# A change to a kernel

A Trainium2 kernel in raw Bass. Each change is traced through the code before it is run; then its result is given, and at the end why.

## The inputs

From the reference program:

~~~python
kernel_name = 'mk_lm_tower_d1_tok_ids768_r4_e337ef'
~~~

The reference program's inputs, by name, type and shape:

~~~text
x: int32 [2, 2048]
L0_tok_tok_table: float32 [50257, 192]
L0_tok_pos_table: float32 [16, 192]
L0_tok_carry_W: float32 [192, 192]
L0_attn_w_qkv: float32 [192, 576]
L0_attn_w_out: float32 [192, 192]
L0_ffn_v_w: float32 [192]
L0_ffn_v_b: float32 []
L0_ffn_gate_w: float32 [192, 8]
L0_ffn_gate_b: float32 [8]
L0_ffn_w1: float32 [8, 192, 768]
L0_ffn_b1: float32 [8, 768]
L0_ffn_w2: float32 [8, 768, 192]
L0_ffn_b2: float32 [8, 192]
L0_ffn_out_w: float32 [2, 192]
L0_ffn_out_b: float32 [192]
L0_ffn_bk_scale: float32 [192]
~~~

## The kernel

This version passes the check below. Parts that the changes do not touch are left out, as marked.

~~~python
import numpy as np
import concourse.bass as bass
from concourse import mybir
from contextlib import ExitStack
F32 = mybir.dt.float32
BF16 = mybir.dt.bfloat16
I32 = mybir.dt.int32
U32 = mybir.dt.uint32
ALU = mybir.AluOpType
ACT = mybir.ActivationFunctionType
AX = mybir.AxisListType
P = 128
B, S, C = 2, 2048, 192
H, D = 12, 16
E, F = 8, 768
N = B * S
CB = C - P
TB = S // P
NT = B * TB
CT = 4
CW = CT * P
NCH = N // CW
QC = S // CW
# ... lines 24 to 27 left out
ET = (2 * N + E * (P - 1)) // P
# ... lines 29 to 31 left out
FEAT_CLAMP = 10.0
# ... lines 33 to 36 left out
class Tally:
    def __init__(self, sem, base=0):
        self.sem, self.base, self.n = sem, base, 0
    def add(self, ins, k=1):
        ins.then_inc(self.sem, k)
        self.n += k
        return self.base + self.n
def ds(start, n):
    return bass.ds(start, n)
def hold(eng, sem, value):
    eng.wait_ge(sem, value)
    eng.nop(nofuse=True)
# ... lines 49 to 52 left out
        sb = lambda name, shape, dt=F32: ctx.enter_context(nc.sbuf_tensor(name, shape, dt))
        ps = lambda name, shape, dt=F32: ctx.enter_context(nc.psum_tensor(name, shape, dt))
        sem = lambda name: ctx.enter_context(nc.semaphore(name))
# ... lines 56 to 69 left out
        xa, xb = sb("x1_t_a", [P, CW]), sb("x1_t_b", [CB, CW])
# ... lines 71 to 75 left out
        loaded = sem("a_loaded")
        ids_in = sem("a_ids_in")
        gathered = [sem("a_gathered0"), sem("a_gathered1")]
# ... lines 79 to 88 left out
        xt_ready = sem("a_xt_ready")
# ... lines 90 to 99 left out
            def _(sp):
                sp.dma_start(idx[:], x.rearrange("b (p c) -> p b c", c=TB)).then_inc(ids_in, 16)
                for dst, src in ((ct_a[:], carry_t[0:P]), (ct_b[:], carry_t[P:C]), (prt_a[:], pos_rev_t[0:P]),
                                 (prt_b[:], pos_rev_t[P:C]), (wqk_a[:], w_qkv[0:P, 0:2 * C]),
                                 (wqk_b[:], w_qkv[P:C, 0:2 * C])):
                    sp.dma_start(dst, src).then_inc(loaded, 16)
                sp.dma_start(prow[:].rearrange("p c n -> p (c n)"),
                             pos_rev.rearrange("(a c) n -> a (c n)", a=1).to_broadcast([P, TB * C])).then_inc(loaded, 16)
                with sp.Fori(0, NCH) as i:
                    for m in range(3):
                        sp.wait_ge(piece1, 3 * i + m + 1)
                        sp.wait_ge(piece2, 3 * i + m + 1)
                        sp.wait_ge(piece3, 3 * i + m + 1)
                        sp.dma_start(g.qk_parts[:, P * m:P * (m + 1), ds(i * CW, CW)].rearrange("t p n -> p t n"),
                                     parts[:, m]).then_inc(stored, 16)
                    hold(sp, stored, 48 * i + 48)
# ... lines 116 to 237 left out
def attention(nc, g):
# ... lines 239 to 241 left out
    with ExitStack() as ctx:
        sb = lambda name, shape, dt=F32: ctx.enter_context(nc.sbuf_tensor(name, shape, dt))
        ps = lambda name, shape, dt=F32: ctx.enter_context(nc.psum_tensor(name, shape, dt))
        sem = lambda name: ctx.enter_context(nc.semaphore(name))
# ... lines 246 to 260 left out
        ones_made = sem("b_ones_made")
# ... lines 262 to 293 left out
        with nc.Block() as block:
            @block.sync
            def _(sp):
                load_k(sp, 0)
                load_q(sp, 0)
                load_q(sp, 1)
                load_k(sp, 1)
                load_q(sp, 2)
                load_q(sp, 3)
                with sp.Fori(1, NG - 1) as gg:
                    for r in range(QC):
                        sp.wait_ge(turn_done, gg * QC + r - 3)
                        load_q(sp, gg * QC + r)
                    load_k(sp, gg + 1)
                for r in range(QC):
                    sp.wait_ge(turn_done, (NG - 1) * QC + r - 3)
                    load_q(sp, (NG - 1) * QC + r)
# ... lines 311 to 334 left out
            def _(pe):
# ... lines 336 to 343 left out
                def sweep(i, kt, half):
                    h, t = kt // CT, kt % CT
                    pe.wait_ge(sweep_slots, i * SWEEP + 2 * kt + half + 1)
                    for c in range(2):
                        k0 = half * HALF + c * CW
                        ins = nc.tensor.matmul(ps_sweep[half][:, c * CW:(c + 1) * CW],
# ... lines 350 to 353 left out
                def mix(i, kt):
# ... lines 355 to 358 left out
                    for h in range(HG):
                        ins = nc.tensor.matmul(ps_out[32 * h:32 * (h + 1), :], vcur[:, kt, h, :], probs[:, kt % 2, h, :],
# ... lines 361 to 411 left out
            def _(act):
# ... lines 413 to 431 left out
            def _(dve):
# ... lines 433 to 445 left out
                def cut_max(i):
                    chain = Tally(neg_chain, i * 3)
# ... lines 448 to 488 left out
def mix_heads_and_gate(nc, g, w_out, gate_rows, gate_bias, w1, b1, w2, b2_rows):
    with ExitStack() as ctx:
        sb = lambda name, shape, dt=F32: ctx.enter_context(nc.sbuf_tensor(name, shape, dt))
        ps = lambda name, shape, dt=F32: ctx.enter_context(nc.psum_tensor(name, shape, dt))
        sem = lambda name: ctx.enter_context(nc.semaphore(name))
# ... lines 494 to 501 left out
        xa, xb = sb("x2_t_a", [P, CW]), sb("x2_t_b", [CB, CW])
# ... lines 503 to 506 left out
        loaded, weights_in = sem("c_loaded"), sem("c_weights_in")
        zeroed, zeros_made, sums_zeroed = sem("c_zeroed"), sem("c_zeros_made"), sem("c_sums_zeroed")
        heads_ready, mixed_out = sem("c_heads_ready"), sem("c_mixed_out")
        chained, var_ready, sd_ready = sem("c_chain"), sem("c_var_ready"), sem("c_sd_ready")
        x2_ready, turned, xt_ready = sem("c_x2_ready"), sem("c_turned"), sem("c_xt_ready")
        gated, gate_read, x2_stored = sem("c_gated"), sem("c_gate_read"), sem("c_x2_stored")
        with nc.Block() as block:
            @block.sync
            def _(sp):
# ... lines 516 to 523 left out
                sp.dma_start(g.w1_a[:], w1[:, 0:P, :].rearrange("e k f -> k e f")).then_inc(weights_in, 16)
                sp.dma_start(g.w1_b[0:CB], w1[:, P:C, :].rearrange("e k f -> k e f")).then_inc(weights_in, 16)
                sp.dma_start(g.w1_b[CB:CB + 1], b1.rearrange("(a e) f -> a e f", a=1)).then_inc(weights_in, 16)
                for e in range(E):
                    sp.dma_start(g.w2[:, e], w2[e].rearrange("(j k) n -> k j n", k=P)).then_inc(weights_in, 16)
                sp.wait_ge(zeros_made, 1)
                sp.dma_start(g.sums[0:N].rearrange("(t p) n -> p t n", p=P),
                             zeros[:].unsqueeze(1).to_broadcast([P, NT, C])).then_inc(sums_zeroed, 16)
                sp.dma_start(g.sums[N:N + P], zeros[:]).then_inc(sums_zeroed, 16)
                sp.dma_start(g.x2_rows[N:N + P], zeros[:]).then_inc(sums_zeroed, 16)
                with sp.Fori(0, NCH) as i:
                    sp.wait_ge(x2_ready, i + 1)
                    sp.dma_start(g.x2_rows[ds(i * CW, CW)].rearrange("(t p) n -> p t n", p=P), x2[:]).then_inc(x2_stored, 16)
                    hold(sp, x2_stored, 16 * i + 16)
                sp.wait_ge(sums_zeroed, 48)
                sp.wait_ge(weights_in, 16 * (4 + E))
            @block.gpsimd
            def _(pool):
                pool.memset(wo[:], 0.0).then_inc(zeroed, 1)
                pool.memset(zeros[:], 0.0).then_inc(zeros_made, 1)
            @block.scalar
            def _(act):
                with act.Fori(0, NCH) as i:
                    act.wait_ge(mixed_out, i)
                    nc.scalar.activation(heads[:], g.mixed[:, ds((i // QC) * HGS, HGS), ds((i % QC) * CW, CW)],
                                         ACT.Copy).then_inc(heads_ready, 1)
                    act.wait_ge(var_ready, i + 1)
                    nc.scalar.activation(sd[:], ve[:], ACT.Sqrt).then_inc(sd_ready, 1)
                    act.wait_ge(turned, i + 1)
                    act.wait_ge(gated, i)
                    nc.scalar.activation(xa[:], ps_ta[:], ACT.Copy).then_inc(xt_ready, 1)
                    nc.scalar.activation(xb[:], ps_tb[:], ACT.Copy).then_inc(xt_ready, 1)
            @block.tensor
            def _(pe):
                pe.wait_ge(loaded, 16 * 7)
                with pe.Fori(0, NCH) as i:
                    pe.wait_ge(heads_ready, i + 1)
                    pe.wait_ge(x2_ready, i)
                    for j in range(CT):
                        for a in range(HGS):
                            last = nc.tensor.matmul(ps_o[j // 2][:, (j % 2) * C:(j % 2 + 1) * C],
                                                    heads[:, a, j * P:(j + 1) * P], wo[:, a, :],
                                                    start=(a == 0), stop=(a == HGS - 1))
                    last.then_inc(mixed_out, 1)
                    pe.wait_ge(x2_ready, i + 1)
                    for j in range(CT):
                        nc.tensor.transpose(ps_ta[:, j * P:(j + 1) * P], x2[:, j, 0:P], g.ident[:])
                        last = nc.tensor.transpose(ps_tb[:, j * P:(j + 1) * P], x2[:, j, P:C], g.ident[:])
                    last.then_inc(turned, 1)
                    pe.wait_ge(xt_ready, 2 * i + 2)
                    pe.wait_ge(gate_read, i)
                    for j in range(CT):
                        dst = ps_l[:, j * (E + 1):(j + 1) * (E + 1)]
                        nc.tensor.matmul(dst, xa[:, j * P:(j + 1) * P], gw_a[:], start=True, stop=False)
                        last = nc.tensor.matmul(dst, xb[:, j * P:(j + 1) * P], gw_b[:], start=False, stop=True)
                    last.then_inc(gated, 1)
            @block.vector
            def _(dve):
                per_turn = 2 + 2 * CT + 1 + CT - 1
                with dve.Fori(0, NCH) as i:
                    chain = Tally(chained, i * per_turn)
# ... lines 585 to 588 left out
                    hold(dve, chain.sem, n)
# ... lines 590 to 592 left out
                    hold(dve, chain.sem, n)
                    for j in range(CT):
                        n = chain.add(nc.vector.bn_aggr(mv[:, j, :], stats[:, j, :]))
                    dve.wait_ge(chain.sem, n)
# ... lines 597 to 599 left out
                    dve.wait_ge(chain.sem, n)
                    dve.wait_ge(turned, i)
                    dve.wait_ge(x2_stored, 16 * i)
                    for j in range(CT):
                        ins = nc.vector.tensor_scalar(x2[:, j, :], g.h[:, ds(CT * i + j, 1), :]
# ... lines 605 to 608 left out
                        else:
                            ins.then_inc(x2_ready, 1)
                    assert chain.n == per_turn
                    dve.wait_ge(gated, i + 1)
                    dve.wait_ge(loaded, 16 * 7)
                    nc.vector.tensor_tensor(g.logits[:, ds(CT * i, CT), :],
                                            ps_l[:].rearrange("p (j n) -> p j n", j=CT),
                                            gb[:].unsqueeze(1).to_broadcast([P, CT, E + 1]), ALU.add).then_inc(gate_read, 1)
class Chain:
    def __init__(self, eng, sem):
        self.eng, self.sem, self.n = eng, sem, 0
    def step(self, ins):
        ins.then_inc(self.sem, 1)
        self.n += 1
        self.eng.wait_ge(self.sem, self.n)
def route(nc, g):
    with ExitStack() as ctx:
        sb = lambda name, shape, dt=F32: ctx.enter_context(nc.sbuf_tensor(name, shape, dt))
        ps = lambda name, shape, dt=F32: ctx.enter_context(nc.psum_tensor(name, shape, dt))
        sem = lambda name: ctx.enter_context(nc.semaphore(name))
# ... lines 629 to 636 left out
        before = sb("r_before", [P, P])
# ... lines 638 to 663 left out
        with nc.Block() as block:
            @block.gpsimd
            def _(pool):
                pool.iota(iota[:], [[1, P]], base=0, channel_multiplier=0,
                          allow_small_or_imprecise_dtypes=True).then_inc(const, 1)
                pool.iota(prefer[:], [[-1, E]], base=E, channel_multiplier=0,
                          allow_small_or_imprecise_dtypes=True).then_inc(const, 1)
                pool.iota(ids1[:], [[P, NT]], base=1, channel_multiplier=1,
                          allow_small_or_imprecise_dtypes=True).then_inc(const, 1)
                pool.iota(dummy[:], [[1, 1]], base=N + 1, channel_multiplier=1,
                          allow_small_or_imprecise_dtypes=True).then_inc(const, 1)
                pool.memset(before[:], 1.0).then_inc(const, 1)
                pool.memset(ones[:], 1.0).then_inc(const, 1)
                pool.memset(go_on[:], 1.0).then_inc(const, 1)
                pool.wait_ge(const, 7)
                pool.affine_select(out=before[:], in_=before[:], compare_op=ALU.is_gt, fill=0.0, base=0,
                                   pattern=[[1, P]], channel_multiplier=-1).then_inc(const, 1)
                pool.memset(go_on[:, :, 0:1], 0.0).then_inc(const, 1)
            @block.scalar
            def _(act):
                act.wait_ge(shifted, 1)
                nc.scalar.activation(ex[:], pr[:], ACT.Exp).then_inc(exped, 1)
            @block.tensor
            def _(pe):
                pe.wait_ge(const, 9)
                pe.wait_ge(picked, 1)
                mask = by_expert[:].rearrange("p e t -> p (e t)")
                nc.tensor.matmul(ps_rank[:], before[:], mask, start=True, stop=True)
                nc.tensor.matmul(ps_total[:], ones[:], mask, start=True, stop=True).then_inc(ranked, 1)
                def place(t, first=False, last=False):
                    for k in range(2):
                        pe.wait_ge(hot_ready, 2 * t + k + 1)
                        nc.tensor.matmul(ps_slots[:], hot[k][:], what[k][:].rearrange("p a j -> p (a j)"),
                                         start=(first and k == 0), stop=(last and k == 1)).then_inc(hot_slots, 1)
                place(0, first=True)
                with pe.Fori(1, NT - 1) as t:
                    place(t)
                place(NT - 1, last=True)
            @block.vector
            def _(dve):
# ... lines 704 to 708 left out
                v.tensor_tensor(pr[:], lg, wide(m[:]), ALU.subtract).then_inc(shifted, 1)
# ... lines 710 to 755 left out
                with dve.Fori(0, NT) as t:
                    for k in range(2):
# ... lines 758 to 761 left out
                        v.tensor_scalar(what[k][:, 1, :], iota[:, 0:ET], at, top[k][:, ds(t, 1)],
                                        ALU.is_equal, ALU.mult).then_inc(hot_ready, 1)
                dve.wait_ge(hot_slots, 2 + 2 * NT)
                c.step(v.tensor_copy(idf[:], ps_slots[:, 0:ET]))
                c.step(v.tensor_copy(g.slot_weight[:], ps_slots[:, ET:2 * ET]))
# ... lines 767 to 904 stand in the diff
        flip = sb("s_flip", [P, P])
        mats = sb("s_mats", [HI, P, 3, 5])
        w = sb("s_w", [HI, 2])
        num, nd = sb("s_num", [HI, 5]), sb("s_nd", [HI, 5])
        sq, norm, rnorm = sb("s_sq", [HI, 2]), sb("s_norm", [HI, 1]), sb("s_rnorm", [HI, 1])
        carry = sb("s_carry", [HI, 2, P])
        back = sb("s_back", [P, 2, B])
        win = sb("s_w_in", [P, 2, L])
        d = sb("s_d", [P, 2, TB, L])
        sqw, qw = sb("s_sq_wide", [P, 2, L]), sb("s_q_wide", [P, L])
        z = sb("s_z", [P, 2, B, TB])
# ... lines 916 to 931 stand in the diff
            @block.gpsimd
            def _(pool):
                pool.memset(flip[:], 0.0).then_inc(const, 1)
                pool.wait_ge(const, 1)
                pool.affine_select(out=flip[:], in_=flip[:], compare_op=ALU.not_equal, fill=1.0, base=-(P - 1),
                                   pattern=[[1, P]], channel_multiplier=1).then_inc(const, 1)
            @block.tensor
            def _(pe):
                pe.wait_ge(const, 2)
                pe.wait_ge(maps_made, 1)
                for s in range(2):
                    for col in range(2):
                        for ri in range(2):
                            q = (s * 2 + col) * 2 + ri
                            src = y[:, TB + s, ri, col, :]
# ... lines 947 to 959 stand in the diff
                c = Chain(dve, chained)
                logit = g.logits[:, :, E].rearrange("p (b c) -> p b c", b=B)
                for lanes, src in ((a[:, 0:B, :], logit), (a[:, B:L, :], logit[:, :, ::-1])):
                    c.step(v.tensor_scalar(lanes, src, V_MAX, -V_MAX, ALU.min, ALU.max))
# ... lines 964 to 967 left out
                for s in range(TB):
# ... lines 969 to 971 left out
                    c.step(v.tensor_tensor(t[:], t[:], y[:, s], ALU.subtract))
                    c.step(v.tensor_tensor(y[:, s + 2, 0], t[:, 0], y[:, s + 1, 1], ALU.add))
                    ins = v.tensor_tensor(y[:, s + 2, 1], t[:, 1], y[:, s + 1, 0], ALU.subtract)
                    if s < TB - 1:
# ... lines 976 to 986 stand in the diff
                    at = lambda s, col, ri: ps_m[lane, ((s * 2 + col) * 2 + ri) * P:((s * 2 + col) * 2 + ri + 1) * P]
                    for s, e0 in ((0, 0), (1, 3)):
                        for ri in range(2):
                            c.step(v.tensor_copy(mats[lane, :, 0, e0 + ri], at(s, 0, ri)))
                            c.step(v.tensor_copy(mats[lane, :, 1, e0 + ri], at(s, 1, ri)))
                        c.step(v.tensor_scalar(mats[lane, :, 2, e0], at(s, 1, 1), -1.0, None, ALU.mult))
# ... lines 993 to 1002 stand in the diff
                    m = chain.add(v.scalar_tensor_tensor(out=nd[:], in0=of(2), scalar=w[:, 1:2], in1=num[:], op0=ALU.mult, op1=ALU.add))
                    dve.wait_ge(chained, m)
                    m = chain.add(v.tensor_tensor_reduce(sq[:], nd[:, 3:5], nd[:, 3:5], 1.0, 0.0, ALU.mult, ALU.add, norm[:]))
                    dve.wait_ge(chained, m)
                    m = chain.add(v.reciprocal(rnorm[:], norm[:]))
                    dve.wait_ge(chained, m)
                    m = chain.add(v.tensor_tensor_reduce(sq[:], nd[:, 0:2], nd[:, 3:5], rnorm[:, 0:1], 0.0, ALU.mult, ALU.add, w[:, 0:1]))
                    dve.wait_ge(chained, m)
                    m = chain.add(v.tensor_tensor_reduce(sq[:], nd[:, 1:3], nd[:, 3:5], rnorm[:, 0:1], 0.0, ALU.mult, ALU.add, w[:, 1:2]))
# ... lines 1012 to 1058 stand in the diff
        part = ctx.enter_context(nc.sbuf_tensor("f_sums", [P, NCH, CT, C], F32))
        sums_in = [sem(f"f_sums_in{i}") for i in range(NCH)]
        done, stored = sem("f_done"), sem("f_stored")
        with nc.Block() as block:
            @block.sync
            def _(sp):
                for i in range(NCH):
                    sp.dma_start(part[:, i], g.sums[i * CW:(i + 1) * CW].rearrange("(t p) n -> p t n", p=P)).then_inc(sums_in[i], 16)
                for i in range(NCH):
                    b, c0 = i // QC, (i % QC) * CT
                    sp.wait_ge(done, i + 1)
                    sp.dma_start(out[b].rearrange("(p c) n -> p c n", c=TB)[:, c0:c0 + CT, :],
                                 g.h[:, i * CT:(i + 1) * CT, :]).then_inc(stored, 16)
                sp.wait_ge(stored, 16 * NCH)
            @block.vector
            def _(dve):
                for i in range(NCH):
                    dve.wait_ge(sums_in[i], 16)
                    hc = g.h[:, i * CT:(i + 1) * CT, :]
                    nc.vector.tensor_tensor(hc, hc, part[:, i], ALU.add).then_inc(done, 1)
def build(nc, x, tok_table, pos_rev, pos_rev_t, carry_t, w_qkv, w_out, gate_rows, gate_bias, w1, b1, w2, b2_rows,
# ... lines 1080 to 1082 left out
    g.x2_rows = nc.dram_tensor("x2_rows", [N + P, C], F32)
    g.sums = nc.dram_tensor("expert_sums", [N + P, C], F32)
    with ExitStack() as keep:
        sb = lambda ctx, name, shape, dt=F32: ctx.enter_context(nc.sbuf_tensor(name, shape, dt))
        g.ident = sb(keep, "ident", [P, P])
        g.h = sb(keep, "h", [P, NT, C])
        g.logits = sb(keep, "logits", [P, NT, E + 1])
        g.expert_of = sb(keep, "expert_of", [P, ET], I32)
        g.slot_token = sb(keep, "slot_token", [P, ET], I32)
        g.slot_weight = sb(keep, "slot_weight", [P, ET])
# ... lines 1093 to 1095 left out
            g.v = sb(attn, "v_all", [P, NT, C])
            embed_and_project(nc, g, x, tok_table, pos_rev, pos_rev_t, carry_t, w_qkv)
            attention(nc, g)
        g.b2 = sb(keep, "b2_all", [P, E, C])
        g.w1_a, g.w1_b = sb(keep, "w1_a", [P, E, F]), sb(keep, "w1_b", [CB + 1, E, F])
# ... lines 1101 to 1108 stand in the diff
    import concourse.bacc as _bacc
    from concourse import mybir as _mybir
    from concourse.bass_utils import run_bass_kernel_spmd as _run
    I = {k: _np.asarray(v) for k, v in inputs.items()}
    pos = I["L0_tok_pos_table"][::-1]
# ... lines 1114 to 1139 left out
~~~

## The check

Each version is built for the chip and then run in the instruction-level simulator with its race detector on. The run must end, and the outputs must be finite and agree with the reference within bounds. A version can fail by a data race, a semaphore race, a deadlock, NaN or inf, wrong values, a read of memory that it has not written, or a refusal by the build. The simulator fills memory that was never written with NaN and refuses most reads of bytes that still belong to an earlier tile.

## Change 1, to the kernel above

~~~diff
--- before.py
+++ after.py
@@ -767,138 +767,20 @@
                 c.step(v.tensor_scalar(unused[:], idf[:], 0.0, dummy[:, 0:1], ALU.is_equal, ALU.mult))
                 c.step(v.tensor_tensor(idf[:], idf[:], unused[:], ALU.add))
                 c.step(v.tensor_scalar(g.slot_token[:], idf[:], -1.0, None, ALU.add))
-def experts(nc, g):
+def experts_and_spectrum(nc, g, out_rows):
+    FT = F // P
+    L = 2 * B
+    HI = 32 + B
+    CARRY_STEPS = 3
+    CARRY_END = (P - 1) // CARRY_STEPS + 1
+    CARRY_END -= (CARRY_END + 1) % 2
+    RUN = CARRY_END + 3
+    RUN_STEPS = 2
+    RUN_END = RUN + TB // RUN_STEPS
+    ADD_TILES = 2
     with ExitStack() as ctx:
         sb = lambda name, shape, dt=F32: ctx.enter_context(nc.sbuf_tensor(name, shape, dt))
-        ps = lambda name, shape, dt=F32: ctx.enter_context(nc.psum_tensor(name, shape, dt))
         sem = lambda name: ctx.enter_context(nc.semaphore(name))
-        FT = F // P
-        ids_in, ids_out = sb("e_ids_gather", [P, 1], I32), sb("e_ids_scatter", [P, 1], I32)
-        xg = sb("e_x", [P, C])
-        xa, xb = sb("e_x_t_a", [P, P]), sb("e_x_t_b", [CB + 1, P])
-        hid, hid_t = sb("e_hidden", [P, F]), sb("e_hidden_t", [P, F])
-        y = sb("e_y", [P, C])
-        yw = sb("e_y_weighted", [P, C])
-        ps_x = ps("ps_x", [P, 2 * P])
-        ps_h = ps("ps_h", [P, 1024])
-        ps_ht = ps("ps_ht", [P, 1024])
-        ps_y = ps("ps_y", [P, C])
-        ones_made = sem("e_ones")
-        id1, id2 = sem("e_ids_gather_ready"), sem("e_ids_scatter_ready")
-        gathered, x_turned, xt_ready = sem("e_gathered"), sem("e_x_turned"), sem("e_xt_ready")
-        hidden, gelu_done, h_turned, ht_ready = sem("e_hidden_done"), sem("e_gelu"), sem("e_h_turned"), sem("e_ht_ready")
-        y_done, y_ready, yw_ready, added = sem("e_y_done"), sem("e_y_ready"), sem("e_yw_ready"), sem("e_added")
-        with nc.Block() as block:
-            @block.gpsimd
-            def _(pool):
-                pool.memset(xb[CB:CB + 1, :], 1.0).then_inc(ones_made, 1)
-                pool.wait_ge(ones_made, 1)
-                def gather(j):
-                    pool.wait_ge(x_turned, j)
-                    pool.tensor_copy(ids_in[:], g.slot_token[:, ds(j, 1)]).then_inc(id1, 1)
-                    hold(pool, id1, j + 1)
-                    pool.indirect_dma_start(out=xg[:], out_offset=None, in_=g.x2_rows[:],
-                                            in_offset=bass.IndirectOffsetOnAxis(ap=ids_in[:, 0:1], axis=0)
-                                            ).then_inc(gathered, 16)
-                def add(j):
-                    pool.wait_ge(added, 16 * j)
-                    pool.tensor_copy(ids_out[:], g.slot_token[:, ds(j, 1)]).then_inc(id2, 1)
-                    pool.wait_ge(id2, j + 1)
-                    hold(pool, yw_ready, j + 1)
-                    pool.indirect_dma_start(out=g.sums[:], in_=yw[:], in_offset=None,
-                                            out_offset=bass.IndirectOffsetOnAxis(ap=ids_out[:, 0:1], axis=0),
-                                            compute_op=ALU.add).then_inc(added, 16)
-                gather(0)
-                gather(1)
-                with pool.Fori(0, ET - 2) as j:
-                    gather(j + 2)
-                    add(j)
-                add(ET - 2)
-                add(ET - 1)
-                pool.wait_ge(added, 16 * ET)
-            @block.tensor
-            def _(pe):
-                def turn_x(j):
-                    pe.wait_ge(gathered, 16 * j + 16)
-                    pe.wait_ge(xt_ready, 2 * j)
-                    nc.tensor.transpose(ps_x[:, 0:P], xg[:, 0:P], g.ident[:])
-                    nc.tensor.transpose(ps_x[0:CB, P:2 * P], xg[:, P:C], g.ident[:]).then_inc(x_turned, 1)
-                def up(j, e):
-                    pe.wait_ge(xt_ready, 2 * j + 2)
-                    pe.wait_ge(gelu_done, j)
-                    for c0, c1 in ((0, 512), (512, F)):
-                        nc.tensor.matmul(ps_h[:, c0:c1], xa[:], g.w1_a[:, ds(e, 1), c0:c1].rearrange("p a n -> p (a n)"),
-                                         start=True, stop=False)
-                        last = nc.tensor.matmul(ps_h[:, c0:c1], xb[:],
-                                                g.w1_b[:, ds(e, 1), c0:c1].rearrange("p a n -> p (a n)"),
-                                                start=False, stop=True)
-                    last.then_inc(hidden, 1)
-                def turn_h(j):
-                    pe.wait_ge(gelu_done, j + 1)
-                    pe.wait_ge(ht_ready, j)
-                    for k in range(FT):
-                        last = nc.tensor.transpose(ps_ht[:, k * P:(k + 1) * P], hid[:, k * P:(k + 1) * P], g.ident[:])
-                    last.then_inc(h_turned, 1)
-                def down(j, e):
-                    pe.wait_ge(ht_ready, j + 1)
-                    pe.wait_ge(y_ready, j)
-                    for k in range(FT):
-                        last = nc.tensor.matmul(ps_y[:], hid_t[:, k * P:(k + 1) * P],
-                                                g.w2[:, ds(e, 1), k, :].rearrange("p a n -> p (a n)"),
-                                                start=(k == 0), stop=(k == FT - 1))
-                    last.then_inc(y_done, 1)
-                expert = lambda j: pe.value_load(g.expert_of[0:1, ds(j, 1)], min_val=0, max_val=E - 1)
-                pe.wait_ge(ones_made, 1)
-                turn_x(0)
-                up(0, expert(0))
-                turn_x(1)
-                turn_h(0)
-                with pe.Fori(1, ET - 1) as j:
-                    up(j, expert(j))
-                    turn_x(j + 1)
-                    down(j - 1, expert(j - 1))
-                    turn_h(j)
-                up(ET - 1, expert(ET - 1))
-                down(ET - 2, expert(ET - 2))
-                turn_h(ET - 1)
-                down(ET - 1, expert(ET - 1))
-            @block.scalar
-            def _(act):
-                def copy_x(j):
-                    act.wait_ge(x_turned, j + 1)
-                    act.wait_ge(hidden, j)
-                    nc.scalar.activation(xa[:], ps_x[:, 0:P], ACT.Copy).then_inc(xt_ready, 1)
-                    nc.scalar.activation(xb[0:CB, :], ps_x[0:CB, P:2 * P], ACT.Copy).then_inc(xt_ready, 1)
-                def gelu(j):
-                    act.wait_ge(hidden, j + 1)
-                    act.wait_ge(h_turned, j)
-                    nc.scalar.activation(hid[:], ps_h[:, 0:F], ACT.Gelu_apprx_tanh).then_inc(gelu_done, 1)
-                copy_x(0)
-                with act.Fori(0, ET - 1) as j:
-                    gelu(j)
-                    copy_x(j + 1)
-                gelu(ET - 1)
-            @block.vector
-            def _(dve):
-                with dve.Fori(0, ET) as j:
-                    dve.wait_ge(h_turned, j + 1)
-                    dve.wait_ge(y_done, j)
-                    nc.vector.tensor_copy(hid_t[:], ps_ht[:, 0:F]).then_inc(ht_ready, 1)
-                    e = dve.value_load(g.expert_of[0:1, ds(j, 1)], min_val=0, max_val=E - 1)
-                    dve.wait_ge(y_done, j + 1)
-                    dve.wait_ge(yw_ready, j)
-                    nc.vector.tensor_tensor(y[:], ps_y[:], g.b2[:, ds(e, 1), :].rearrange("p a n -> p (a n)"),
-                                            ALU.add).then_inc(y_ready, 1)
-                    dve.wait_ge(y_ready, j + 1)
-                    dve.wait_ge(added, 16 * j)
-                    nc.vector.tensor_scalar(yw[:], y[:], g.slot_weight[:, ds(j, 1)], None, ALU.mult).then_inc(yw_ready, 1)
-def spectral(nc, g, out_rows):
-    with ExitStack() as ctx:
-        sb = lambda name, shape, dt=F32: ctx.enter_context(nc.sbuf_tensor(name, shape, dt))
-        ps = lambda name, shape, dt=F32: ctx.enter_context(nc.psum_tensor(name, shape, dt))
-        sem = lambda name: ctx.enter_context(nc.semaphore(name))
-        L = 2 * B
-        HI = 32 + B
         a = sb("s_a", [P, L, TB])
         y = sb("s_y", [P, TB + 2, 2, 2, L])
         t = sb("s_t", [P, 2, 2, L])
@@ -916,16 +798,13 @@
         z2, zn = sb("s_z_sq", [P, 2, B, TB]), sb("s_z_norm", [P, B, TB])
         rows = sb("s_rows", [P, 4, C])
         rows_s = sb("s_rows_scaled", [P, 3, C])
-        ps_m = ps("ps_mats", [HI, 1024])
-        ps_w, ps_wb = ps("ps_carry", [P, 2, B]), ps("ps_carry_back", [P, 2, B])
-        ps_f = ps("ps_flip", [P, 2 * B])
         const, loaded = sem("s_const"), sem("s_loaded")
         chained = sem("s_chain")
         maps_made, maps_turned, carried, carry_back, back_read, flipped = (
             sem("s_maps_made"), sem("s_maps_turned"), sem("s_carried"), sem("s_carry_back"), sem("s_back_read"),
             sem("s_flipped"))
         finished = sem("s_finished")
-        with nc.Block() as block:
+        with nc.psum_tensor("ps_mats", [HI, 1024], F32) as ps_m, nc.Block() as block:
             @block.sync
             def _(sp):
                 sp.dma_start(rows[:].rearrange("p a n -> p (a n)"), out_rows.to_broadcast([P, 4 * C])).then_inc(loaded, 16)
@@ -947,13 +826,6 @@
                             nc.tensor.matmul(ps_m[0:B, q * P:(q + 1) * P], src[:, 0:B], g.ident[:], start=True, stop=True)
                             last = nc.tensor.matmul(ps_m[32:32 + B, q * P:(q + 1) * P], src[:, B:L], flip[:], start=True, stop=True)
                 last.then_inc(maps_turned, 1)
-                pe.wait_ge(carried, 1)
-                for ri in range(2):
-                    nc.tensor.matmul(ps_w[:, ri, :], carry[0:B, ri, :], g.ident[0:B, 0:B], start=True, stop=True)
-                    last = nc.tensor.matmul(ps_wb[:, ri, :], carry[32:32 + B, ri, :], g.ident[32:32 + B, 32:32 + B], start=True, stop=True)
-                last.then_inc(carry_back, 1)
-                pe.wait_ge(back_read, 1)
-                nc.tensor.matmul(ps_f[:], flip[:], back[:].rearrange("p r b -> p (r b)"), start=True, stop=True).then_inc(flipped, 1)
             @block.vector
             def _(dve):
                 v = nc.vector
@@ -976,11 +848,14 @@
                         c.step(ins)
                     else:
                         ins.then_inc(maps_made, 1)
-                c.step(v.memset(mats[:], 1.0))
                 c.step(v.memset(w[:], 0.0))
                 c.step(v.memset(num[:], 1.0))
                 c.step(v.memset(nd[:], 1.0))
+                c.step(v.memset(mats[:], 1.0))
                 c.step(v.memset(carry[:], 0.0))
+                dve.wait_ge(loaded, 16)
+                c.step(v.tensor_tensor(rows_s[:], rows[:, 0:3], rows[:, 3:4].to_broadcast([P, 3, C]), ALU.mult))
+                c.step(v.tensor_tensor(g.b2[:], g.b2[:], rows_s[:, 2:3].to_broadcast([P, E, C]), ALU.add))
                 dve.wait_ge(maps_turned, 1)
                 for p0 in (0, 32):
                     lane = slice(p0, p0 + B)
@@ -993,10 +868,157 @@
                         c.step(v.tensor_copy(mats[lane, :, 2, e0 + 1], at(s, 1, 0)))
                     for k in range(3):
                         c.step(v.tensor_scalar(mats[lane, :, k, 2], mats[lane, :, k, 0], -1.0, None, ALU.mult))
-                per_turn = 7
-                base = c.n
-                with dve.Fori(0, P - 1) as n:
-                    chain = Tally(chained, base + n * per_turn)
+                g.chained_to = c.n
+        ids_in = [sb(f"e_ids_gather{r}", [P, 1], I32) for r in range(2)]
+        ids_out = [sb(f"e_ids_scatter{r}", [P, 1], I32) for r in range(2)]
+        xg = [sb(f"e_x{r}", [P, C]) for r in range(2)]
+        xa, xb = sb("e_x_t_a", [P, P]), sb("e_x_t_b", [CB + 1, P])
+        hid, hid_t = sb("e_hidden", [P, F]), sb("e_hidden_t", [P, F])
+        yt = sb("e_y", [P, C])
+        yw = sb("e_y_weighted", [P, C])
+        ps = lambda name, shape, dt=F32: ctx.enter_context(nc.psum_tensor(name, shape, dt))
+        ps_x = ps("ps_x", [P, 2 * P])
+        ps_h = ps("ps_h", [P, 1024])
+        ps_ht = ps("ps_ht", [P, 1024])
+        ps_y = ps("ps_y", [P, C])
+        ps_c = ps("ps_carry", [P, 3, 2 * B])
+        ones_made = sem("e_ones")
+        id1, id2 = sem("e_ids_gather_ready"), sem("e_ids_scatter_ready")
+        gathered = [sem(f"e_gathered{r}") for r in range(2)]
+        x_turned, xt_ready = sem("e_x_turned"), sem("e_xt_ready")
+        hidden, gelu_done, h_turned, ht_ready = sem("e_hidden_done"), sem("e_gelu"), sem("e_h_turned"), sem("e_ht_ready")
+        y_done, y_ready, yw_ready, added = sem("e_y_done"), sem("e_y_ready"), sem("e_yw_ready"), sem("e_added")
+        with nc.Block() as block:
+            @block.gpsimd
+            def _(pool):
+                pool.memset(xb[CB:CB + 1, :], 1.0).then_inc(ones_made, 1)
+                pool.wait_ge(ones_made, 1)
+                def gather(j, r):
+                    if not isinstance(j, int) or j >= 2:
+                        pool.wait_ge(x_turned, j - 1)
+                    pool.tensor_copy(ids_in[r][:], g.slot_token[:, ds(j, 1)]).then_inc(id1, 1)
+                    hold(pool, id1, j + 1)
+                    pool.indirect_dma_start(out=xg[r][:], out_offset=None, in_=g.x2_rows[:],
+                                            in_offset=bass.IndirectOffsetOnAxis(ap=ids_in[r][:, 0:1], axis=0)
+                                            ).then_inc(gathered[r], 16)
+                def add(j, r):
+                    pool.wait_ge(added, 16 * j)
+                    pool.tensor_copy(ids_out[r][:], g.slot_token[:, ds(j, 1)]).then_inc(id2, 1)
+                    pool.wait_ge(id2, j + 1)
+                    hold(pool, yw_ready, j + 1)
+                    pool.indirect_dma_start(out=g.sums[:], in_=yw[:], in_offset=None,
+                                            out_offset=bass.IndirectOffsetOnAxis(ap=ids_out[r][:, 0:1], axis=0),
+                                            compute_op=ALU.add).then_inc(added, 16)
+                for j in range(3):
+                    gather(j, j % 2)
+                with pool.Fori(0, (ET - 3) // 2) as k:
+                    for r in range(2):
+                        j = k * 2 + 1 + r
+                        gather(j + 2, (1 + r) % 2)
+                        add(j - 1, r)
+                for j in range(ET - 3, ET):
+                    add(j, j % 2)
+                pool.wait_ge(added, 16 * ET)
+            @block.tensor
+            def _(pe):
+                def turn_x(j, r):
+                    pe.wait_ge(gathered[r], (j - r) * 8 + 16)
+                    pe.wait_ge(xt_ready, 2 * j)
+                    nc.tensor.transpose(ps_x[:, 0:P], xg[r][:, 0:P], g.ident[:])
+                    nc.tensor.transpose(ps_x[0:CB, P:2 * P], xg[r][:, P:C], g.ident[:]).then_inc(x_turned, 1)
+                def up(j):
+                    e = pe.value_load(g.expert_of[0:1, ds(j, 1)], min_val=0, max_val=E - 1)
+                    pe.wait_ge(xt_ready, 2 * j + 2)
+                    pe.wait_ge(gelu_done, j)
+                    for c0, c1 in ((0, 512), (512, F)):
+                        nc.tensor.matmul(ps_h[:, c0:c1], xa[:], g.w1_a[:, ds(e, 1), c0:c1].rearrange("p a n -> p (a n)"),
+                                         start=True, stop=False)
+                        last = nc.tensor.matmul(ps_h[:, c0:c1], xb[:],
+                                                g.w1_b[:, ds(e, 1), c0:c1].rearrange("p a n -> p (a n)"),
+                                                start=False, stop=True)
+                    last.then_inc(hidden, 1)
+                def turn_h(j):
+                    pe.wait_ge(gelu_done, j + 1)
+                    pe.wait_ge(ht_ready, j)
+                    for k in range(FT):
+                        last = nc.tensor.transpose(ps_ht[:, k * P:(k + 1) * P], hid[:, k * P:(k + 1) * P], g.ident[:])
+                    last.then_inc(h_turned, 1)
+                def down(j):
+                    e = pe.value_load(g.expert_of[0:1, ds(j, 1)], min_val=0, max_val=E - 1)
+                    pe.wait_ge(ht_ready, j + 1)
+                    pe.wait_ge(y_ready, j)
+                    for k in range(FT):
+                        last = nc.tensor.matmul(ps_y[:], hid_t[:, k * P:(k + 1) * P],
+                                                g.w2[:, ds(e, 1), k, :].rearrange("p a n -> p (a n)"),
+                                                start=(k == 0), stop=(k == FT - 1))
+                    last.then_inc(y_done, 1)
+                def tile(j, r):
+                    up(j)
+                    turn_x(j + 1, 1 - r)
+                    down(j - 1)
+                    turn_h(j)
+                pe.wait_ge(ones_made, 1)
+                turn_x(0, 0)
+                up(0)
+                turn_x(1, 1)
+                turn_h(0)
+                with pe.Fori(0, (CARRY_END - 1) // 2) as k:
+                    tile(k * 2 + 1, 1)
+                    tile(k * 2 + 2, 0)
+                tile(CARRY_END, 1)
+                tile(CARRY_END + 1, 0)
+                pe.wait_ge(carried, 1)
+                for ri in range(2):
+                    nc.tensor.matmul(ps_c[:, 0, ri * B:(ri + 1) * B], carry[0:B, ri, :], g.ident[0:B, 0:B], start=True, stop=True)
+                    last = nc.tensor.matmul(ps_c[:, 1, ri * B:(ri + 1) * B], carry[32:32 + B, ri, :],
+                                            g.ident[32:32 + B, 32:32 + B], start=True, stop=True)
+                last.then_inc(carry_back, 1)
+                tile(CARRY_END + 2, 1)
+                pe.wait_ge(back_read, 1)
+                nc.tensor.matmul(ps_c[:, 2, :], flip[:], back[:].rearrange("p r b -> p (r b)"),
+                                 start=True, stop=True).then_inc(flipped, 1)
+                with pe.Fori(0, (ET - 1 - RUN) // 2) as k:
+                    tile(k * 2 + RUN, 0)
+                    tile(k * 2 + RUN + 1, 1)
+                assert (ET - 1 - RUN) % 2 == 0 and RUN % 2 == 0
+                up(ET - 1)
+                down(ET - 2)
+                turn_h(ET - 1)
+                down(ET - 1)
+            @block.scalar
+            def _(act):
+                with act.Fori(0, ET) as j:
+                    act.wait_ge(hidden, j + 1)
+                    act.wait_ge(h_turned, j)
+                    nc.scalar.activation(hid[:], ps_h[:, 0:F], ACT.Gelu_apprx_tanh).then_inc(gelu_done, 1)
+            @block.vector
+            def _(dve):
+                v = nc.vector
+                def copy_x(j):
+                    dve.wait_ge(x_turned, j + 1)
+                    dve.wait_ge(hidden, j)
+                    v.tensor_copy(xa[:], ps_x[:, 0:P]).then_inc(xt_ready, 1)
+                    v.tensor_copy(xb[0:CB, :], ps_x[0:CB, P:2 * P]).then_inc(xt_ready, 1)
+                def copy_h(j):
+                    dve.wait_ge(h_turned, j + 1)
+                    dve.wait_ge(y_done, j)
+                    v.tensor_copy(hid_t[:], ps_ht[:, 0:F]).then_inc(ht_ready, 1)
+                def weigh(j):
+                    e = dve.value_load(g.expert_of[0:1, ds(j, 1)], min_val=0, max_val=E - 1)
+                    dve.wait_ge(y_done, j + 1)
+                    dve.wait_ge(yw_ready, j)
+                    v.tensor_tensor(yt[:], ps_y[:], g.b2[:, ds(e, 1), :].rearrange("p a n -> p (a n)"),
+                                    ALU.add).then_inc(y_ready, 1)
+                    dve.wait_ge(y_ready, j + 1)
+                    dve.wait_ge(added, 16 * j)
+                    v.tensor_scalar(yw[:], yt[:], g.slot_weight[:, ds(j, 1)], None, ALU.mult).then_inc(yw_ready, 1)
+                def tile(j):
+                    copy_x(j + 1)
+                    weigh(j - 1)
+                    copy_h(j)
+                chain_base = g.chained_to
+                def carry_step(n):
+                    chain = Tally(chained, chain_base + n * 7)
                     of = lambda k: mats[:, ds(n, 1), k, :].rearrange("p a e -> p (a e)")
                     m = chain.add(v.scalar_tensor_tensor(out=num[:], in0=of(1), scalar=w[:, 0:1], in1=of(0), op0=ALU.mult, op1=ALU.add))
                     dve.wait_ge(chained, m)
@@ -1012,47 +1034,84 @@
                     dve.wait_ge(chained, m)
                     m = chain.add(v.tensor_copy(carry[:, :, ds(n + 1, 1)].rearrange("p r a -> p (r a)"), w[:]))
                     dve.wait_ge(chained, m)
-                    assert chain.n == per_turn
-                c.n = base + per_turn * (P - 1)
+                    return m
+                run_base = chain_base + 7 * (P - 1) + 2
+                def run_step(s):
+                    chain = Tally(chained, run_base + s * 7)
+                    def then(ins):
+                        dve.wait_ge(chained, chain.add(ins))
+                    re, im = (d[:, ri, ds(s, 1), :].rearrange("p a l -> p (a l)") for ri in range(2))
+                    then(v.tensor_tensor(re, a[:, :, ds(s, 1)].rearrange("p l a -> p (l a)"), win[:, 0, :], ALU.subtract))
+                    then(v.tensor_scalar(im, win[:, 1, :], -1.0, -1.0, ALU.mult, ALU.add))
+                    both = d[:, :, ds(s, 1), :].rearrange("p r a l -> p r (a l)")
+                    then(v.tensor_tensor(sqw[:], both, both, ALU.mult))
+                    then(v.tensor_tensor(qw[:], sqw[:, 0, :], sqw[:, 1, :], ALU.add))
+                    then(v.reciprocal(qw[:], qw[:]))
+                    then(v.tensor_tensor(win[:, 0, :], re, qw[:], ALU.mult))
+                    then(v.scalar_tensor_tensor(out=win[:, 1, :], in0=im, scalar=-1.0, in1=qw[:], op0=ALU.mult, op1=ALU.mult))
+                def features(c):
+                    for ri in range(2):
+                        c.step(v.tensor_tensor(z[:, ri], d[:, ri, :, 0:B].rearrange("p s b -> p b s"),
+                                               d[:, ri, ::-1, B:L].rearrange("p s b -> p b s"), ALU.add))
+                    c.step(v.tensor_tensor(z[:, 0], z[:, 0], a[:, 0:B, :], ALU.subtract))
+                    c.step(v.tensor_scalar(z[:, 1], z[:, 1], 1.0, None, ALU.add))
+                    c.step(v.tensor_tensor(z2[:], z[:], z[:], ALU.mult))
+                    c.step(v.tensor_tensor(zn[:], z2[:, 0], z2[:, 1], ALU.add))
+                    c.step(v.reciprocal(zn[:], zn[:]))
+                    c.step(v.tensor_tensor(z[:, 0], z[:, 0], zn[:], ALU.mult))
+                    c.step(v.scalar_tensor_tensor(out=z[:, 1], in0=z[:, 1], scalar=-1.0, in1=zn[:], op0=ALU.mult, op1=ALU.mult))
+                    c.step(v.tensor_scalar(z[:], z[:], FEAT_CLAMP, -FEAT_CLAMP, ALU.min, ALU.max))
+                def add_features(k):
+                    zf = z[:].rearrange("p r b c -> p r (b c)")
+                    for ri in range(2):
+                        if ri:
+                            dve.wait_ge(finished, (2 * k + 1) * ADD_TILES)
+                        for q in range(ADD_TILES):
+                            tt = k * ADD_TILES + q
+                            hr = g.h[:, ds(tt, 1), :].rearrange("p a n -> p (a n)")
+                            v.scalar_tensor_tensor(out=hr, in0=rows_s[:, ri, :], scalar=zf[:, ri, ds(tt, 1)], in1=hr,
+                                                   op0=ALU.mult, op1=ALU.add).then_inc(finished, 1)
+                copy_x(0)
+                copy_x(1)
+                copy_h(0)
+                with dve.Fori(1, CARRY_END) as j:
+                    copy_x(j + 1)
+                    carry_step((j - 1) * CARRY_STEPS)
+                    weigh(j - 1)
+                    copy_h(j)
+                    for q in range(1, CARRY_STEPS):
+                        carry_step((j - 1) * CARRY_STEPS + q)
+                tile(CARRY_END)
+                n = 0
+                for n in range((CARRY_END - 1) * CARRY_STEPS, P - 1):
+                    carry_step(n)
                 v.memset(sq[:], 0.0).then_inc(carried, 1)
+                c = Chain(dve, chained)
+                c.n = chain_base + 7 * (P - 1)
+                tile(CARRY_END + 1)
                 dve.wait_ge(carry_back, 1)
-                c.step(v.tensor_copy(win[:, :, 0:B], ps_w[:]))
-                v.tensor_copy(back[:], ps_wb[:]).then_inc(back_read, 1)
+                c.step(v.tensor_copy(win[:, :, 0:B], ps_c[:, 0, :].rearrange("p (r b) -> p r b", r=2)))
+                v.tensor_copy(back[:], ps_c[:, 1, :].rearrange("p (r b) -> p r b", r=2)).then_inc(back_read, 1)
+                tile(CARRY_END + 2)
                 dve.wait_ge(flipped, 1)
-                c.step(v.tensor_copy(win[:, :, B:L], ps_f[:].rearrange("p (r b) -> p r b", r=2)))
-                for s in range(TB):
-                    re, im = d[:, 0, s, :], d[:, 1, s, :]
-                    c.step(v.tensor_tensor(re, a[:, :, s], win[:, 0, :], ALU.subtract))
-                    c.step(v.tensor_scalar(im, win[:, 1, :], -1.0, -1.0, ALU.mult, ALU.add))
-                    if s < TB - 1:
-                        c.step(v.tensor_tensor(sqw[:], d[:, :, s, :], d[:, :, s, :], ALU.mult))
-                        c.step(v.tensor_tensor(qw[:], sqw[:, 0, :], sqw[:, 1, :], ALU.add))
-                        c.step(v.reciprocal(qw[:], qw[:]))
-                        c.step(v.tensor_tensor(win[:, 0, :], re, qw[:], ALU.mult))
-                        c.step(v.scalar_tensor_tensor(out=win[:, 1, :], in0=im, scalar=-1.0, in1=qw[:], op0=ALU.mult, op1=ALU.mult))
-                for ri in range(2):
-                    c.step(v.tensor_tensor(z[:, ri], d[:, ri, :, 0:B].rearrange("p s b -> p b s"),
-                                           d[:, ri, ::-1, B:L].rearrange("p s b -> p b s"), ALU.add))
-                c.step(v.tensor_tensor(z[:, 0], z[:, 0], a[:, 0:B, :], ALU.subtract))
-                c.step(v.tensor_scalar(z[:, 1], z[:, 1], 1.0, None, ALU.add))
-                c.step(v.tensor_tensor(z2[:], z[:], z[:], ALU.mult))
-                c.step(v.tensor_tensor(zn[:], z2[:, 0], z2[:, 1], ALU.add))
-                c.step(v.reciprocal(zn[:], zn[:]))
-                c.step(v.tensor_tensor(z[:, 0], z[:, 0], zn[:], ALU.mult))
-                c.step(v.scalar_tensor_tensor(out=z[:, 1], in0=z[:, 1], scalar=-1.0, in1=zn[:], op0=ALU.mult, op1=ALU.mult))
-                c.step(v.tensor_scalar(z[:], z[:], FEAT_CLAMP, -FEAT_CLAMP, ALU.min, ALU.max))
-                dve.wait_ge(loaded, 16)
-                c.step(v.tensor_tensor(rows_s[:], rows[:, 0:3], rows[:, 3:4].to_broadcast([P, 3, C]), ALU.mult))
-                c.step(v.tensor_tensor(g.h[:], g.h[:], rows_s[:, 2:3].to_broadcast([P, NT, C]), ALU.add))
-                with dve.Fori(0, NT) as tt:
-                    hr = g.h[:, ds(tt, 1), :].rearrange("p a n -> p (a n)")
-                    zf = z[:].rearrange("p r b c -> p r (b c)")
-                    v.scalar_tensor_tensor(out=hr, in0=rows_s[:, 0, :], scalar=zf[:, 0, ds(tt, 1)], in1=hr,
-                                           op0=ALU.mult, op1=ALU.add).then_inc(finished, 1)
-                    dve.wait_ge(finished, 2 * tt + 1)
-                    v.scalar_tensor_tensor(out=hr, in0=rows_s[:, 1, :], scalar=zf[:, 1, ds(tt, 1)], in1=hr,
-                                           op0=ALU.mult, op1=ALU.add).then_inc(finished, 1)
-                    dve.wait_ge(finished, 2 * tt + 2)
+                c.step(v.tensor_copy(win[:, :, B:L], ps_c[:, 2, :].rearrange("p (r b) -> p r b", r=2)))
+                assert c.n == run_base
+                with dve.Fori(RUN, RUN_END) as j:
+                    tile(j)
+                    for q in range(RUN_STEPS):
+                        run_step((j - RUN) * RUN_STEPS + q)
+                c.n = run_base + 7 * TB
+                tile(RUN_END)
+                features(c)
+                sets = NT // ADD_TILES
+                with dve.Fori(RUN_END + 1, ET - 1) as j:
+                    tile(j)
+                    add_features(j - (RUN_END + 1))
+                weigh(ET - 2)
+                copy_h(ET - 1)
+                for k in range(ET - 1 - (RUN_END + 1), sets):
+                    add_features(k)
+                weigh(ET - 1)
 def finish(nc, g, out):
     with ExitStack() as ctx:
         sem = lambda name: ctx.enter_context(nc.semaphore(name))
@@ -1101,8 +1160,7 @@
         g.w2 = sb(keep, "w2_all", [P, E, F // P, C])
         mix_heads_and_gate(nc, g, w_out, gate_rows, gate_bias, w1, b1, w2, b2_rows)
         route(nc, g)
-        spectral(nc, g, out_rows)
-        experts(nc, g)
+        experts_and_spectrum(nc, g, out_rows)
         finish(nc, g, out)
 def kernel(**inputs):
     import numpy as _np
~~~

### Trace

**1. Hunks in order.**
- Hunk 1 replaces `experts` and the head of `spectral` with `experts_and_spectrum` and adds constants.
- Hunk 2 drops `ps_w`, `ps_wb`, `ps_f` and scopes `ps_m` to the first block.
- Hunk 3 removes the carry and flip matmuls from the first block, with their waits on `carried` and `back_read`.
- Hunk 4 reorders memsets, moves `rows_s` up and adds `rows_s[:, 2:3]` into `g.b2`.
- Hunk 5 opens a second block: doubled `ids_in`, `ids_out`, `xg`, `gathered`; new `ps_c`; `copy_x` moves to DVE; the carry and flip matmuls sit between tiles.
- Hunk 6 interleaves carry, run and feature steps with expert tiles on DVE.
- Hunk 7 changes the call in `build`.

**2. Constants.** N=4096, TB=16, NT=32. ET=(8192+1016)//128=71. CARRY_END=127//3+1=43, minus 44%2=0, so 43. RUN=46, RUN_END=54. The asserts hold: (70-46)%2=0 and 46%2=0.

**3. Coverage.** Pool gathers 0..2, then k=0..33 gives j=1..68: gathers 3..70, adds 0..67, tail adds 68..70. Gather j+2 uses slot (1+r)%2; k=0 gives gather 3 in slot 1 and gather 4 in slot 0, matching j%2. PE runs tiles 1..42, 43, 44, 45, then k=0..11 gives 46..69, then the tail for 70. DVE runs 1..42, 43, 44, 45, 46..53, 54, 55..69 and the tail. Every index appears once on each engine.

**4. Gather slots.** Can gather j overwrite `xg[r]` or `ids_in[r]` early? `pool.wait_ge(x_turned, j - 1)` means turns 0..j-2 are complete, and turn j-2 waited for gather j-2 to land. PE waits `(j - r) * 8 + 16`: j=0 gives 16, j=3 gives 32, j=70 gives 576=36×16. One DMA is in flight per semaphore. `add` keeps `added >= 16*j` ahead of the `ids_out` write, so that slot is free.

**5. Deadlock among tiles?** `copy_x(j+1)` needs `x_turned >= j+2` and `hidden >= j+1`, given by `up(j)` and `turn_x(j+1)` at the head of PE tile j. `up(j)` needs `xt_ready >= 2j+2` from `copy_x(j)` in DVE tile j-1. `weigh(j-1)` needs `added >= 16(j-1)`, that is add(j-2). On Pool add(j-2) follows gather(j+1), which needs only `x_turned >= j`. No cycle forms.

PE waits `carried` after tile 44. Its `turn_h(44)` needs `ht_ready >= 44` from `copy_h(43)`, and `down(43)` needs `y_ready >= 43` from `weigh(42)`; both lie in DVE tile 43, before the memset that raises `carried`. `back_read` comes after DVE tile 44, which PE tile 44 feeds. `flipped` follows PE tile 45, whose `turn_h(45)` needs `copy_h(44)`, issued before the `carry_back` wait. All waits are met.

**6. Chain counts.** The loop covers carry steps 0..125 and the tail `range(126, 127)` gives 126. Then `c.n` = base+889, two `c.step` calls give base+891 = `run_base`; the `back` copy raises `back_read` only. Run steps 0..15 add 112, equal to `7 * TB`. The last run step now also updates `win`, which nothing reads afterwards. `w` and `win` are read only after a `chained` wait on their writer.

**7. PSUM space.** `ps_x` 1 KiB, `ps_h` 4 KiB, `ps_ht` 4 KiB, `ps_y` 768 B, `ps_c` 48 B: seven banks of eight if each starts a bank. `ps_m` is released with the first block. The SBUF total cannot be formed, since the shapes of earlier kept tensors are partly left out.

**8. `ps_c` against DVE.** Carry matmuls wait `carried`; DVE reads after `carry_back`; the flip matmul waits `back_read`, raised by the second copy after the first copy's chain wait; the last read waits `flipped`. PE and DVE never share that bank at once.

**9. `ps_c` between the carry matmuls.** The four matmuls in order:
- `ps_c[:, 0, 0:2]` from `carry[0:2]`, `g.ident[0:2, 0:2]`: operands start at partition 0.
- `ps_c[:, 1, 0:2]` from `carry[32:34]`, `g.ident[32:34, 32:34]`: operands start at partition 32.
- The same pair again for ri=1; only the last carries `then_inc(carry_back, 1)`.

The Trainium skill, "TensorE: Matmul & The Clock Gate", states that the row tile follows the operands' start partition and that small-K matmuls in distinct row groups run concurrently. These are row tiles 0 and 32 with K=2. Both write all 128 partitions, at bytes 0..15 and 16..31 of one 48-byte tensor, so one bank and the same four quadrants. Formerly they wrote separate tensors, `ps_w` and `ps_wb`.

Does anything order them? No wait or increment lies between them. The Trainium skill, "PSUM — Partial Sum Buffer", states that different row tiles may not access one bank at the same time, that software must synchronise them, and that with 1-2 fp32 columns the collision gives silently wrong results. Each matmul writes 2 columns. In-order start and completion does not keep them from overlapping. This is an unordered PSUM bank conflict, reached on every run after PE tile 44.

**10. `add_features`.** Calls k=0..14 in the loop, k=15 in the tail. Call k raises `finished` four times; before ri=1 the count is 4k+2 = `(2k+1)*2`, so both ri=0 writes are complete. Call 15 waits 62. Different calls touch different `g.h` tiles, and `z` is complete through the last `c.step`.

**11. `g.b2` fold.** The row was added once to every token of `g.h`. It now enters as Σ slot_weight × row over a token's two slots, equal only if those weights sum to 1. The lines forming `top[k]` (710 to 755) are left out. The DVE write to `g.b2` ends with a chain wait in the first block, before any `weigh`.

**12. DVE neighbours.** `xa` and `xb[0:CB]` are rewritten after `hidden >= j`; `xb[CB]` comes from the Pool memset that PE awaits through `ones_made`. Both `copy_x` copies read `ps_x` after `x_turned`, and `turn_x(j)` waits `xt_ready >= 2j`. `v.memset(sq[:], 0.0)` follows the chain wait on the last `carry` write. DVE copies from fp32 PSUM into SBUF are legal.

**13. Weighing.** Counts, slots and cross-engine waits close. One fault stands on the printed lines: row tiles 0 and 32 write the single `ps_c` bank back to back with nothing between them. It is met mid-kernel on every schedule, ahead of the final comparison, where the `g.b2` fold is only a possible error. The forecast is a data race in the form of a PSUM bank conflict.

Verdict before the run: it fails with a data race (chance of passing: 27 in 100).

### Result

The version failed with a data race.

~~~text
PsumBankConflict: PSUM bank conflict (core 0): PE WRITE(ps_carry) and the earlier PE WRITE(ps_carry) both use PSUM bank 6, partitions 0-31, and nothing orders them: the earlier instruction is PE instruction #5951 and engine PE is only synchronized with PE instructions through #5936. PSUM collision: two Tensor Engine matmuls from different row tiles (stationary operands at SBUF partitions 0 and 32, tiling mode 32x128) write the same PSUM bank quadrant (partitions 0-127 and 0-127) without ordering. The PE array runs different row tiles of one tiling mode concurrently; on trn2 this is NRT error 1004 (PSUM_COLLISION) at 4 or more fp32 columns per matmul and silently wrong sums at 1-2 columns.
Prior Instruction I-5638 :  PE Matmult wait:S[s_carried]>=1 out=[dt.float32@ps_carry_set:[[12, 128], [1, 2]]] in=[dt.float32@ident_set:[[128, 2], [1, 2]], dt.float32@s_carry_set:[[256, 2], [1, 128]]] start_tensor_calc=True stop_tensor_calc=True tile_size=(32, 128) tile_position=(0, 0) 
Current Instruction I-5639 :  PE Matmult out=[dt.float32@ps_carry_set+4:[[12, 128], [1, 2]]] in=[dt.float32@ident_set+4128:[[128, 2], [1, 2]], dt.float32@s_carry_set+8192:[[256, 2], [1, 128]]] start_tensor_calc=True stop_tensor_calc=True tile_size=(32, 128) tile_position=(32, 0) 
~~~

## Trying a fix

Step 9 found this: I-5638 and I-5639, row tiles 0 and 32, write `ps_carry` in bank 6 unordered. The repair can order them or separate their banks; a second tensor restores the former `ps_w`/`ps_wb` separation without stalling PE. No other printed pair shares the slip.

~~~diff
--- before.py
+++ after.py
@@ -883,4 +883,5 @@
         ps_y = ps("ps_y", [P, C])
         ps_c = ps("ps_carry", [P, 3, 2 * B])
+        ps_cb = ps("ps_carry_back", [P, 2 * B])
         ones_made = sem("e_ones")
         id1, id2 = sem("e_ids_gather_ready"), sem("e_ids_scatter_ready")
@@ -971,5 +972,5 @@
                 for ri in range(2):
                     nc.tensor.matmul(ps_c[:, 0, ri * B:(ri + 1) * B], carry[0:B, ri, :], g.ident[0:B, 0:B], start=True, stop=True)
-                    last = nc.tensor.matmul(ps_c[:, 1, ri * B:(ri + 1) * B], carry[32:32 + B, ri, :],
+                    last = nc.tensor.matmul(ps_cb[:, ri * B:(ri + 1) * B], carry[32:32 + B, ri, :],
                                             g.ident[32:32 + B, 32:32 + B], start=True, stop=True)
                 last.then_inc(carry_back, 1)
@@ -1092,5 +1093,5 @@
                 dve.wait_ge(carry_back, 1)
                 c.step(v.tensor_copy(win[:, :, 0:B], ps_c[:, 0, :].rearrange("p (r b) -> p r b", r=2)))
-                v.tensor_copy(back[:], ps_c[:, 1, :].rearrange("p (r b) -> p r b", r=2)).then_inc(back_read, 1)
+                v.tensor_copy(back[:], ps_cb[:].rearrange("p (r b) -> p r b", r=2)).then_inc(back_read, 1)
                 tile(CARRY_END + 2)
                 dve.wait_ge(flipped, 1)
~~~

Row tile 0 alone now writes `ps_c` before `carry_back`, and row tile 32 alone writes `ps_cb`. The flip matmul still waits for `back_read`, after both DVE copies. The tensors fill seven banks, consistent with `ps_carry` in bank 6, so the new one should take bank 7. The remaining risk is a fault after tile 44, chiefly the `g.b2` fold, which needs each token's two weights to sum to one; a pass is likelier. Chance of passing: 85 in 100.

The patched version passed the check.

The run confirms that the carry matmuls no longer conflict and that the outputs agree within bounds; the patched version was not run on a chip. Giving `ps_cb` its own tensor cures the fault with no added wait. It gives up part of the merge: one more PSUM tensor, with `ps_c[:, 1, :]` left unused. A semaphore wait at each change of row tile would also do. No run tested the `g.b2` fold alone.

## Why change 1 failed

The rule comes from the message and the Trainium skill, "PSUM — Partial Sum Buffer": different row tiles may not write one bank quadrant at the same time, and software must order them. Disjoint columns and queue order do not help. Before the change, the separate tensors kept the pair apart.

A chip would be harmed: at 2 columns per matmul both sources give silently wrong sums rather than an error (not run on a chip).

The trace in hindsight. Step 9 decided it and held.

Step 7 assumed that each PSUM tensor starts a bank. Bank 6 in the message fits this: 1+2+2+1 banks precede `ps_c`. Its SBUF total could not be formed, and the build accepted the kernel.

Step 11 rested on left-out lines for the slot weights. The patched version keeps the `g.b2` fold and passed, so the fold agrees with the reference within bounds on these inputs in the simulator.

To carry over. When a change puts the outputs of several matmuls in one PSUM bank, list those matmuls and compare their operands' start partitions. Small-K matmuls from different row tiles of one tiling mode that write the same quadrants need separate banks, or a wait or an explicit drain between them, even on disjoint columns.
